# A change to a kernel

A Trainium2 kernel in raw Bass. Each change is traced through the code before it is run; then its result is given, and at the end why.

## The inputs

From the reference program:

~~~python
kernel_name = 'mk_flamingo_gated_d4_seqx_r8_5f686c'
~~~

The reference program's inputs, by name, type and shape:

~~~text
x: float32 [8, 128, 512]
ctx_4096: float32 [8, 128, 512]
mask_BxSxS2_bk0: bool [8, 128, 128]
g_xattn: float32 [4]
g_ffn: float32 [4]
L0_xattn_position_bias: float32 [32, 128, 128]
L0_xattn_ln_weight: float32 [512]
L0_xattn_w_q: float32 [4096, 512]
L0_xattn_w_k: float32 [4096, 512]
L0_xattn_w_v: float32 [4096, 512]
L0_xattn_w_out: float32 [512, 4096]
L0_ffn_W_base: float32 [512, 512]
L0_ffn_b_base: float32 [512]
L0_ffn_W_router: float32 [8, 512]
L0_ffn_A_stack: float32 [8, 16, 512]
L0_ffn_B_stack: float32 [8, 512, 16]
L1_xattn_Wq: float32 [1536, 512]
L1_xattn_Wk: float32 [384, 512]
L1_xattn_Wv: float32 [384, 512]
L1_xattn_Wo: float32 [512, 1536]
L1_ffn_W_base: float32 [512, 512]
L1_ffn_b_base: float32 [512]
L1_ffn_W_gate: float32 [8, 512]
L1_ffn_A: float32 [8, 16, 512]
L1_ffn_B: float32 [8, 512, 16]
L2_xattn_Wq: float32 [512, 512]
L2_xattn_bq: float32 [512]
L2_xattn_Wk: float32 [512, 512]
L2_xattn_bk: float32 [512]
L2_ffn_weight_q: int32 [512, 512]
L2_ffn_scale: float32 [512, 8]
L2_ffn_zp: float32 [512, 8]
L2_ffn_bias: float32 [512]
L3_xattn_Wq: float32 [512, 512]
L3_xattn_bq: float32 [512]
L3_xattn_Wk: float32 [512, 128]
L3_xattn_bk: float32 [128]
L3_xattn_Wv: float32 [512, 128]
L3_xattn_bv: float32 [128]
L3_xattn_Wo: float32 [512, 512]
L3_xattn_bo: float32 [512]
L3_ffn_w_gate: float32 [256, 512]
L3_ffn_s_wgate: float32 [256]
L3_ffn_w_up: float32 [256, 512]
L3_ffn_s_wup: float32 [256]
L3_ffn_w_down: float32 [512, 256]
L3_ffn_s_wdown: float32 [512]
L3_ffn_inv_gate: float32 [512]
L3_ffn_inv_up: float32 [512]
L3_ffn_inv_inter: float32 [256]
~~~

## The kernel

This version passes the check below. Parts that the changes do not touch are left out, as marked.

~~~python
from contextlib import ExitStack
from collections import namedtuple
import concourse.bass as bass
from concourse import mybir
F32 = mybir.dt.float32
F32R = mybir.dt.float32r
BF16 = mybir.dt.bfloat16
U8 = mybir.dt.uint8
U32 = mybir.dt.uint32
I32 = mybir.dt.int32
ALU = mybir.AluOpType
ACT = mybir.ActivationFunctionType
AX_X = mybir.AxisListType.X
P = 128
NB = 8
D = 512
DC = D // P
# ... lines 18 to 23 left out
NHP = H0 // 2
NE, RANK = 8, 16
# ... lines 26 to 34 left out
U3 = 2 * G3
QMAX = 127.0
ROUND = 12582912.0
SWIGLU_LIMIT = 10.0
# ... lines 39 to 45 stand in the diff
STEP_UNITS, STEP_COPIES = K_UNITS + Q_UNITS, K_UNITS + 1
UNITS_0, COPIES_0 = STEP_UNITS + V_UNITS, STEP_COPIES + V_UNITS
UNITS_2, COPIES_2 = 2 * STEP_UNITS + V_UNITS, 2 * STEP_COPIES + V_UNITS
UNITS_ALL = UNITS_0 + (NHP - 1) * STEP_UNITS + (NHP // 2 - 1) * V_UNITS
# ... lines 50 to 62 left out
def steps(eng, body):
    body(step_at(0))
    with eng.Fori(0, NHP // 2 - 2) as it:
        body(Step(2 * it + 1, 1, it + 1, UNITS_0 + STEP_UNITS + UNITS_2 * it, COPIES_0 + STEP_COPIES + COPIES_2 * it))
        body(Step(2 * it + 2, 0, it + 2, UNITS_0 + UNITS_2 + UNITS_2 * it, COPIES_0 + COPIES_2 + COPIES_2 * it))
    for p in range(NHP - 3, NHP):
        body(step_at(p))
PASSES = ((0, 0), (0, 1), (1, 0))
C_PARTS = [(c, slice(h * HT, (h + 1) * HT)) for c in range(2) for h in range(2)] + [(c, slice(0, NB * P)) for c in (2, 3)]
X_ORDER = [b for k in range(NPAIR) for b in (k, k + NPAIR)]
def build(nc, A, out):
    with ExitStack() as ctx:
        sems = {}
        def S(name):
            if name not in sems:
                sems[name] = ctx.enter_context(nc.semaphore(name))
            return sems[name]
        def sb(stack, name, shape, dt=F32):
            return stack.enter_context(nc.sbuf_tensor(name, shape, dt))
        banks2 = [ctx.enter_context(nc.psum_tensor(f"banks{k}", [P, 2, 512], F32)) for k in range(4)]
        def bank(n):
            return banks2[n // 2][:, n % 2, :]
        x_res = sb(ctx, "x_res", [P, NB, D])
        ident = sb(ctx, "ident", [P, P])
        iota8 = sb(ctx, "iota8", [P, NE])
# ... lines 88 to 94 left out
        ctx_a = ExitStack()
        ctx_w = ExitStack()
        c_raw = sb(ctx_w, "c_raw", [P, DC, NB * P])
        ctx_w.close()
# ... lines 99 to 102 left out
        ctx_w = ExitStack()
        stage_o = sb(ctx_w, "stage_o", [P, 7, 2, P])
        ctx_w.close()
        for m in "okqv":
            ctx_w = ExitStack()
            w_raw[m] = sb(ctx_w, f"w_raw_{m}", [P, w_cols[m]])
            ctx_w.close()
            if m == "v":
                ctx_w = ExitStack()
                x_raw = sb(ctx_w, "x_raw", [P, NB, D])
                ctx_w.close()
            if m == "q":
                ctx_w = ExitStack()
                s_last = sb(ctx_w, "s_last", [P, 2, 4, P])
                at_last = [sb(ctx_w, f"at_last{l}", [P, 2, HT], F32R) for l in range(2)]
                ctx_w.close()
            low = sb(ctx_a, f"w_{m}1", [P, w_cols[m]], F32R)
            w_part[m] = [sb(ctx_a, f"w_{m}0", [P, w_cols[m]], F32R), low]
        ctx_w = ExitStack()
        stage_q = sb(ctx_w, "stage_q", [P, 7, 2, P])
        ctx_w.close()
# ... lines 124 to 126 left out
        ctx_w = ExitStack()
        stage_a = sb(ctx_w, "stage_a", [P, 7, 2, P])
        diag = sb(ctx_w, "diag", [P, NB, P])
        ctx_w.close()
# ... lines 131 to 145 left out
        s_at = lambda p, g: (s_last if is_step(p, NHP - 1) and g >= 2 else sA)[:, g % 2]
        at_at = lambda l, p, g: (at_last if is_step(p, NHP - 1) and g < 2 else atT)[l][:, g % 2, :]
# ... lines 148 to 150 left out
        xrs = sb(ctx_a, "xrs", [P, 2, NB])
        ctx_a.close()
        ctx_b = ExitStack()
# ... lines 154 to 160 stand in the diff
        ctx_g = ExitStack()
        cT_lo = sb(ctx_g, "cT_part1", [P, DC, PT2], F32R)
        ctx_g.close()
        v1_lo1 = sb(ctx_f, "v1_part1_1", [P, 2, KV1 * HD1], F32R)
        sb(ctx_f, "cT_lo_rest", [P, DC * PT2 - 2 * KV1 * HD1])
        sb(ctx_f, "f0_rest", [P, 32])
# ... lines 167 to 172 stand in the diff
        sb(ctx_f, "f1_rest", [P, 32])
        ctx_f.close()
        xh = sb(ctx_b, "xh", [P, 2, D], BF16)
# ... lines 176 to 180 left out
        ctx_g = ExitStack()
        tb = {"f0": sb(ctx_g, "tb_f0", [P, D])}
        ctx_g.close()
        k1_lo[2] = sb(ctx_b, "k1_part1_2", [HD1, 2, 2 * P], F32R)
        tb.update({k: sb(ctx_b, "tb_" + k, [P, D]) for k in ("f1", "f2", "x3")})
        ctx_g = ExitStack()
        xn = sb(ctx_g, "xn", [P, 2, D])
        ctx_g.close()
        pT1_lo = sb(ctx_b, "pT1_part1", [P, 2, G1 * P], F32R)
        ctx_g = ExitStack()
        xnT = sb(ctx_g, "xnT", [P, DC, PT2])
        xb = sb(ctx_g, "xb", [P, 2, D])
# ... lines 193 to 198 stand in the diff
        pT1 = sb(ctx_b, "pT1", [P, 2, G1 * P], F32R)
        cTp = sb(ctx_b, "cTp", [P, DC, PT2])
        lg = sb(ctx_b, "lg", [P, 2, NE])
# ... lines 202 to 206 left out
        oh = sb(ctx_b, "oh", [P, 2, 3, NE])
        ctx_g = ExitStack()
        hs = sb(ctx_g, "hs", [P, 2, P])
        hsT = sb(ctx_g, "hsT", [P, 2, P])
        ctx_g.close()
# ... lines 212 to 215 left out
        ctx_1 = ExitStack()
        in_place, raw1 = {}, {}
        for n, cols in (("wq1", H1 * HD1), ("wk1", KV1 * HD1), ("wv1", KV1 * HD1)):
            high_1 = sb(ctx_1, n + "_0", [P, DC, cols], F32R)
            ctx_x = ExitStack()
            raw1[n] = sb(ctx_x, n + "_raw", [P, DC, cols])
            ctx_x.close()
            in_place[n] = [high_1, sb(ctx_1, n + "_1", [P, DC, cols], F32R)]
        wq1, wk1, wv1 = (in_place[n] for n in ("wq1", "wk1", "wv1"))
        wq1_raw, wk1_raw, wv1_raw = (raw1[n] for n in ("wq1", "wk1", "wv1"))
        wo1, wo1_raw = [], []
        for k in range(2):
            high_1 = sb(ctx_1, f"wo1_0_{k}", [P, NCH, D], F32R)
            ctx_x = ExitStack()
            wo1_raw.append(sb(ctx_x, f"wo1_raw_{k}", [P, NCH, D]))
            ctx_x.close()
            wo1.append([high_1, sb(ctx_1, f"wo1_1_{k}", [P, NCH, D], F32R)])
        q1 = sb(ctx_1, "q1", [HD1, 2, G1, PT2], F32R)
        at1_hi = sb(ctx_1, "at1_0", [P, 2 * NCH, PT2], F32R)
        ctx_x = ExitStack()
        at1_raw = sb(ctx_x, "at1_raw", [P, 2 * NCH, PT2])
        ctx_x.close()
# ... lines 238 to 241 left out
        ctx_1.close()
        ctx_2 = ExitStack()
# ... lines 244 to 250 left out
        ctx_g = ExitStack()
        f1p = [sb(ctx_g, f"f1base_{l}", [P, DC, D], F32R) for l in range(2)]
        ctx_g.close()
        ctx_g = ExitStack()
        wg3 = sb(ctx_g, "wg3", [P, DC, 2 * I3])
        wd3 = sb(ctx_g, "wd3", [P, IC3, D])
        ctx_g.close()
# ... lines 258 to 263 left out
        ctx_p = ExitStack()
# ... lines 265 to 270 left out
        zp2 = sb(ctx_p, "zp2", [P, DC, D])
        ctx_x = ExitStack()
        raw2 = {m: sb(ctx_x, f"w{m}2_raw", [P, DC, D]) for m in "kq"}
        ctx_x.close()
        w2 = [sb(ctx_p, f"w2_{l}", [P, DC, D], F32R) for l in range(2)]
# ... lines 276 to 280 left out
        ctx_p.close()
        ctx_p = ExitStack()
# ... lines 283 to 303 left out
        ctx_p.close()
        ctx_2.close()
        ctx_b.close()
# ... lines 307 to 318 left out
        def pairs_split(eng, body, third, fourth, end):
            with eng.Fori(0, NPAIR - 2) as i:
                body(i, False)
            third()
            body(NPAIR - 2, False)
            fourth()
            body(NPAIR - 1, True)
            end()
        nothing = lambda: None
# ... lines 328 to 331 left out
        def _(sp):
            def load(slot, source):
                sp.dma_start(w_raw[slot][:, 0:source.shape[1]], source).then_inc(S(f"w{slot}_ld"), 16)
            def load_bias(n, par):
                if not (isinstance(n, int) and n < 2):
                    sp.wait_ge(S("s_added"), 4 * (n - 1))
# ... lines 338 to 352 left out
            for k, g in enumerate(("g_xattn", "g_ffn")):
# ... lines 354 to 364 left out
            def head_pair(s):
                p, par, turn, units, _ = s
                if is_step(p, NHP - 1):
                    return
                if par == 0:
                    sp.wait_ge(S("pj"), units)
                    if is_step(p, NHP - 2):
# ... lines 372 to 378 left out
                if is_step(p, NHP - 2):
                    load("k", A["w0o"][NHP - 1])
# ... lines 381 to 387 left out
            def load_ffn(f):
                w = ffn[f]
                sp.dma_start(w["ra"][:, :, 0:NE], A[f + "r"]).then_inc(S("ffn_ld"), 16)
                sp.dma_start(w["ra"][:, :, NE:], A[f + "a"]).then_inc(S("ffn_ld"), 16)
                sp.dma_start(w["base"][:], A[f + "base"]).then_inc(S("ffn_ld"), 16)
                sp.dma_start(w["up"][:], A[f + "up"]).then_inc(S("ffn_ld"), 16)
            def load_ctx(i):
                sp.dma_start(cTp[:], A["ctxT"][:, :, bass.ds(i * PT2, PT2)]).then_inc(S("cT_ld"), 16)
            load_ffn("f0")
            for k in ("f0", "f1", "f2", "x3"):
                sp.dma_start(tb[k][:], row(A["b_" + k])).then_inc(S("tb_ld"), 16)
            load_ctx(0)
            sp.wait_ge(S("res"), NB)
            sp.dma_start(wq1_raw[:], A["wq1"]).then_inc(S("wq1_ld"), 16)
            for t, n in ((wk1_raw, "wk1"), (wv1_raw, "wv1")):
                sp.dma_start(t[:], A[n]).then_inc(S("wkv1_ld"), 16)
            def out_weights(n, kv):
                if not (isinstance(n, int) and n == 0):
                    sp.wait_ge(S("wo1_ld"), 16 * n)
                sp.dma_start(wo1_raw[kv % 2][:], A["wo1"][:, NCH * kv:NCH * (kv + 1), :]).then_inc(S("wo1_ld"), 16)
            out_weights(0, 0)
            out_weights(1, 1)
            def next_ctx(n, i):
                sp.wait_ge(S("cT_used"), n)
                load_ctx(i)
            next_ctx(1, 1)
            for i in range(NPAIR):
                for kv, used in ((2, 1), (3, 3), (4, 4), (5, 6)):
                    if i + 1 < NPAIR or kv < KV1:
                        sp.wait_ge(S("x1_out"), 6 * i + used)
                        out_weights(KV1 * i + kv, kv % KV1)
                if i + 2 < NPAIR:
                    next_ctx(i + 2, i + 2)
            sp.wait_ge(S("x1_s"), NB * KV1)
            load_ffn("f1")
            sp.wait_ge(S("res"), NB * (L1X + 1))
# ... lines 424 to 430 left out
            for c in range(DC):
                for h in range(2):
                    g = 2 * c + h
                    for t, n in ((sc2, "sc2"), (zp2, "zp2")):
# ... lines 435 to 439 left out
            def next_ctk(i):
                sp.wait_ge(S("res"), NB * L2X + 2 * i)
# ... lines 442 to 462 left out
        def _(pool):
            pool.memset(neg_half[:], -0.5)
            pool.memset(ident[:], 0.0)
            pool.iota(iota8[:], pattern=[[1, NE]], base=0, channel_multiplier=0, allow_small_or_imprecise_dtypes=True)
            pool.drain()
            pool.affine_select(out=ident[:], in_=ident[:], compare_op=ALU.not_equal, fill=1.0, base=0,
                               pattern=[[-1, P]], channel_multiplier=1).then_inc(S("const_ready"), 1)
            def split(slot, n):
                pool.wait_ge(S(f"w{slot}_hi"), n + PARTS_0[slot])
                pool.tensor_tensor(w_part[slot][1][:], w_raw[slot][:], w_part[slot][0][:].bitcast(F32),
                                   ALU.subtract).then_inc(S(f"w{slot}_lo"), 1)
            for c in range(DC):
                t = slice(c * 2 * P, (c + 1) * 2 * P)
                pool.wait_ge(S("wk_hi"), min(c, 2) + 1)
                pool.tensor_tensor(w_part["k"][1][:, t], w_raw["k"][:, t], w_part["k"][0][:, t].bitcast(F32),
                                   ALU.subtract).then_inc(S("wk_lo"), 1)
            def first_values(c):
                v = V_PARTS[c]
                pool.wait_ge(S("wv_hi"), c + 1)
                pool.tensor_tensor(w_part["v"][1][:, v], w_raw["v"][:, v], w_part["v"][0][:, v].bitcast(F32),
                                   ALU.subtract).then_inc(S("wv_lo"), 1)
# ... lines 484 to 491 left out
            def head_pair(s):
                p, par, turn, _, _ = s
                if is_step(p, NHP - 1):
# ... lines 495 to 498 left out
                if par == 0 and not is_step(p, NHP - 2):
# ... lines 500 to 502 left out
                pool.wait_ge(S("var_ready"), n + 1)
                pool.tensor_tensor(rstd[:, 0:2], ve[:, 0:2], neg_half[:, 0:2], ALU.pow).then_inc(S("rstd_ready"), 1)
            def add_bias(L, i, t, js=(0, 1)):
# ... lines 506 to 511 stand in the diff
                def body(i, last):
                    add_bias(L, i, t)
                    if L != L2F:
# ... lines 515 to 518 left out
            def rest(parts, raw, name, n=1, c0=0, c1=DC):
                pool.wait_ge(S(name + "_hi"), n)
                for c in range(c0, c1):
                    e = pool.tensor_tensor(parts[1][:, c, :], raw[:, c, :], parts[0][:, c, :].bitcast(F32), ALU.subtract)
                if c1 == DC:
                    e.then_inc(S(name + "_lo"), 1)
            def context_rest(n):
                rest(cTpp, cTp, "cT", n + 1)
                pool.drain().then_inc(S("cT_used"), 1)
            def queries_rest(kv):
                k = slice(NCH * P * kv, NCH * P * (kv + 1))
                pool.wait_ge(S("w1_hi"), kv + 1)
                pool.tensor_tensor(wq1[1][:, :, k], wq1_raw[:, :, k], wq1[0][:, :, k].bitcast(F32), ALU.subtract)\
                    .then_inc(S("w1_lo"), 1)
            def x1_first():
                pool.wait_ge(S("xn_ready"), NB * (L0F - 1) + NB)
                queries_rest(0)
            def x1_end():
                pool.wait_ge(S("wkv1_lo"), 2)
                queries_rest(1)
                pool.wait_ge(S("ffn_out"), NB)
# ... lines 540 to 542 left out
            pairs_split(pool, ffn_pool(L0F, tb["f0"]), nothing, x1_first, x1_end)
            def out_rest(i, kv):
                for c in range(NCH):
                    pool.wait_ge(S("w1_hi"), KV1 + NCH * (KV1 * i + kv) + (max(c, 1) if kv == KV1 - 1 else c) + 1)
                    pool.tensor_tensor(wo1[kv % 2][1][:, c, :], wo1_raw[kv % 2][:, c, :],
                                       wo1[kv % 2][0][:, c, :].bitcast(F32), ALU.subtract).then_inc(S("w1_lo"), 1)
            def split_attended(i, kv, b):
                k, t = slice(NCH * (kv % 2), NCH * (kv % 2) + NCH), slice(b * P, (b + 1) * P)
                pool.wait_ge(S("x1_ah"), 4 * (KV1 * i + kv) + 3 + b)
                pool.tensor_tensor(at1[1][:, k, t], at1_raw[:, k, t], at1[0][:, k, t].bitcast(F32),
                                   ALU.subtract).then_inc(S("x1_at"), 1)
            def x1_pool(i, last):
                rsqrt(NPAIR * (L1X - 1) + i + 1)
# ... lines 556 to 561 left out
                        out_rest(i, 3)
                    if kv + 1 < KV1:
                        for b in range(2):
                            split_attended(i, kv, b)
# ... lines 566 to 577 stand in the diff
                context_rest(NPAIR)
            def x2_weights():
                pool.wait_ge(S("xn_ready"), NB * (L1F - 1) + NB)
                rest(wq2, raw2["q"], "wq2")
            pairs_split(pool, ffn_pool(L1F, tb["f1"]), nothing, x2_weights, x2_end)
            rsqrt(NPAIR * (L2X - 1) + 1)
            context_rest(NPAIR + 1)
            def x2_pool(i, last):
                if not last:
# ... lines 587 to 593 stand in the diff
            pool.memset(vbd[:], 0.0)
            pool.drain()
            pool.affine_select(out=kmask[:], in_=kmask[:], compare_op=ALU.is_ge, fill=0.0, base=0,
                               pattern=[[-HALF3, 2], [-HD3, KV3 // 2]], channel_multiplier=1)
            pool.drain()
            pool.affine_select(out=kmask[:], in_=kmask[:], compare_op=ALU.is_ge, fill=0.0, base=HD3 - 1,
# ... lines 600 to 602 left out
            pairs_ahead(pool, ffn_pool(L2F, tb["f2"]))
# ... lines 604 to 617 left out
            for U, i, u in units3:
# ... lines 619 to 635 left out
                if i == 0 and 2 <= u < 2 + DC + IC3:
# ... lines 637 to 639 left out
                    if c < DC:
                        e = pool.tensor_tensor(wg3[:, c, :], wg3[:, c, :], sgu3[:].rearrange("p w n -> p (w n)"), ALU.mult)
                    else:
# ... lines 643 to 649 stand in the diff
            f3_rsqrt(NPAIR - 1)
            for j in range(2):
                for w in range(2):
                    f3_smooth(NPAIR - 1, j, w)
        @block.scalar
        def _(act):
            def context_chunk(c, t=slice(0, NB * P), part=""):
                act.wait_ge(S(f"c{c}{part}_loaded"), 16)
                act.activation(cT[0][:, c, t], c_raw[:, c, t], ACT.Copy).then_inc(S("c_hi"), 1)
            def round_w(slot, n):
                act.wait_ge(S(f"w{slot}_ld"), 16 * (n + 1))
                act.activation(w_part[slot][0][:], w_raw[slot][:], ACT.Copy).then_inc(S(f"w{slot}_hi"), 1)
            def round_part(slot, t):
                act.activation(w_part[slot][0][:, t], w_raw[slot][:, t], ACT.Copy).then_inc(S(f"w{slot}_hi"), 1)
            def store_half(dst, src, done):
                act.wait_ge(S("pj"), done)
                act.activation(dst, src, ACT.Copy).then_inc(S("pj_out"), 1)
# ... lines 667 to 670 left out
            def round_q(n):
                act.wait_ge(S("q_sum"), n + 1)
                act.activation(w_part["q"][0][:], w_raw["q"][:], ACT.Copy).then_inc(S("wq_hi"), 1)
# ... lines 674 to 690 left out
            def rows_high(k):
                t = slice(k * P, (k + 1) * P)
                if k == NPAIR - 1:
                    act.wait_ge(S("xw_ready"), 3 * k + 2)
                    act.activation(xT[0][:, 0:2, :, t], stage[k][:, 0:2], ACT.Copy).then_inc(S("x_prep"), 1)
                    act.wait_ge(S("xw_ready"), 3 * k + 3)
                    act.activation(xT[0][:, 2:, :, t], stage[k][:, 2:], ACT.Copy).then_inc(S("x_prep"), 1)
                    return
                act.wait_ge(S("xw_ready"), 3 * k + 3)
                act.activation(xT[0][:, :, :, t], stage[k][:], ACT.Copy).then_inc(S("x_prep"), 1)
            def diagonal(k):
                for j, b in enumerate((k, k + NPAIR)):
                    e = act.activation(diag[:, b, :], ident[:], ACT.Copy, scale=xrs[:, 1, 2 * k + j:2 * k + j + 1])
# ... lines 704 to 729 left out
            def store_pT(p, g):
                act.wait_ge(S("tp"), 4 * p + g + 1)
                act.activation(pTA[:, g % 2, :], bank(4), ACT.Copy).then_inc(S("pT_ready"), 1)
            def store_at(p, g):
                act.wait_ge(S("pv"), 4 * p + g + 1)
                act.activation(at_at(0, p, g), bank(5), ACT.Copy).then_inc(S("at_hi"), 1)
            def head_pair(s):
                p, par, turn, units, _ = s
                last = is_step(p, NHP - 1)
# ... lines 739 to 744 left out
                if last:
                    store_pT(p, 0)
                    exps(p, 2)
                    store_at(p, 0)
# ... lines 749 to 754 stand in the diff
                    store_at(p, 3)
                    return
                keys(0)
# ... lines 758 to 770 left out
                if par == 0 and not is_step(p, NHP - 2):
# ... lines 772 to 780 left out
            def store_xnT(L, i, js=(0, 1), banks=(0, 1)):
                for j in js:
                    act.wait_ge(S("tr"), NB * (L - 1) + 2 * i + j + 1)
                    src, t = bank(banks[j]).rearrange("p (c t) -> p c t", c=DC), slice(j * P, (j + 1) * P)
                    if L in WHOLE:
                        act.activation(xnT[:, :, t], src, ACT.Copy).then_inc(S("xnT_ready"), 1)
                    if L in PARTS:
                        act.activation(xnTp[0][:, :, t], src, ACT.Copy).then_inc(S("xnT_hi"), 1)
            def high(part, raw, name):
                act.activation(part[:], raw, ACT.Copy).then_inc(S(name + "_hi"), 1)
# ... lines 791 to 795 left out
            def ffn_act(L):
                second = int(L == L1F)
                def body(i, last):
                    for j in range(2):
                        act.wait_ge(S("ffn_top"), NB * second + 2 * i + j + 1)
                        act.activation(e2[:, j, :], m8[:, j, 0:1], ACT.Exp, bias=m8[:, j, 1:2], scale=-1.0)\
                           .then_inc(S("ffn_e2"), 1)
                    for j in range(2):
                        act.wait_ge(S("ffn_hst"), NB * second + 2 * i + j + 1)
                        act.activation(hsT[:, j, :], bank(2 + j)[:, 256:256 + P], ACT.Copy).then_inc(S("ffn_hsT"), 1)
                    store_next(L, i, last)
                return body
            def x1_act(i, last):
                for c in range(NCH):
                    act.wait_ge(S("k1_mm"), NCH * i + c + 1)
                    src = bank(2 + c).rearrange("p (s b t) -> p b s t", s=2, b=2)
                    act.activation(k1[:, c].rearrange("p b (s t) -> p b s t", s=2), src[0:HD1], ACT.Copy)
                    act.activation(k1[c * BLK:(c + 1) * BLK, G1 - 1].rearrange("p b (s t) -> p b s t", s=2), src[HD1:P],
                                   ACT.Copy).then_inc(S("k1_ready"), 1)
                def queries(kv, c0, c1):
                    act.wait_ge(S("q1_mm"), 8 * i + 2 * kv + c0 // 2 + 1)
                    src = bank(6 + c0 // 2).rearrange("p (c t) -> p c t", c=2)
                    act.activation(q1[:, kv % 2, c0:c1, :], src[0:HD1, 0:c1 - c0], ACT.Copy, scale=float(HD1) ** -0.5)
                    for c in range(c0, c1):
                        e = act.activation(q1[c * BLK:(c + 1) * BLK, kv % 2, G1 - 1, :], src[HD1:P, c - c0], ACT.Copy,
# ... lines 821 to 830 left out
                def probsT(kv, b):
                    for t in range(2):
                        act.wait_ge(S("x1_tp"), 2 * (8 * i + 2 * kv + b) + t + 1)
                        act.activation(pT1[:, t, :], bank(t), ACT.Copy).then_inc(S("x1_pT_hi"), 1)
                def out_high(kv, c0=0, c1=NCH):
                    if c0 == 0:
                        act.wait_ge(S("wo1_ld"), 16 * (KV1 * i + kv + 1))
                    for c in range(c0, c1):
                        act.activation(wo1[kv % 2][0][:, c, :], wo1_raw[kv % 2][:, c, :], ACT.Copy)\
# ... lines 840 to 844 left out
                def attended(kv, b, heads=True, rest=True):
                    src, t = bank(2 + 2 * b).rearrange("p (h t) -> p h t", h=G1), slice(b * P, (b + 1) * P)
                    c0 = NCH * (kv % 2)
                    if heads:
                        act.wait_ge(S("x1_pv"), 8 * i + 2 * kv + b + 1)
                        act.activation(at1_raw[0:HD1, c0:c0 + NCH, t], src[0:HD1, 0:NCH], ACT.Copy)
                    if rest:
                        for c in range(NCH):
                            e = act.activation(at1_raw[HD1:P, c0 + c, t], src[c * BLK:(c + 1) * BLK, G1 - 1], ACT.Copy)
                        e.then_inc(S("x1_ah"), 1)
                def attended_high(kv, b):
                    k, t = slice(NCH * (kv % 2), NCH * (kv % 2) + NCH), slice(b * P, (b + 1) * P)
                    act.activation(at1[0][:, k, t], at1_raw[:, k, t], ACT.Copy).then_inc(S("x1_ah"), 1)
# ... lines 858 to 887 left out
                else:
                    act.wait_ge(S("ffn_ld"), 128)
# ... lines 890 to 902 left out
            def x2_act(i, last):
# ... lines 904 to 908 left out
                for j in range(2):
                    act.wait_ge(S("x2_tp"), 2 * i + j + 1)
                    act.activation(pT2[:, j, :], bank(2 + j)[:, 0:P], ACT.Copy).then_inc(S("x2_pT"), 1)
# ... lines 912 to 954 left out
            def f3_input(i):
                for j in range(2):
                    for w in range(2):
                        act.wait_ge(S("f3_tr"), 4 * i + 2 * j + w + 1)
                        act.activation(qTs[:, w, :, j * P:(j + 1) * P], bank(2 * j + w).rearrange("p (c t) -> p c t", c=DC),
                                       ACT.Copy, bias=-ROUND).then_inc(S("f3_qT"), 1)
# ... lines 961 to 971 left out
            def x1_queries(kv):
                k = slice(NCH * P * kv, NCH * P * (kv + 1))
                act.activation(wq1[0][:, :, k], wq1_raw[:, :, k], ACT.Copy).then_inc(S("w1_hi"), 1)
# ... lines 975 to 1028 left out
        def _(pe):
# ... lines 1030 to 1096 left out
            def out_product(p, b, dst, start=True, stop=True):
                w = wo_final if is_step(p, NHP - 1) else wo_
                if b == 0:
                    pe.wait_ge(S("at_lo"), 4 * p + 3)
                    if is_step(p, NHP - 1):
                        pe.wait_ge(S("wk_lo"), NHP + DC)
# ... lines 1103 to 1113 left out
            def head_pair(s):
# ... lines 1115 to 1167 left out
                if last:
# ... lines 1169 to 1175 left out
                    pe.wait_ge(S("s_added"), 4 * p + 1)
                    scores(2)
                    begin(5, 1)
                    pe.wait_ge(S("s_added"), 4 * p + 2)
# ... lines 1180 to 1187 left out
                    pe.wait_ge(S("s_added"), 4 * p + 4)
# ... lines 1189 to 1196 left out
                    for b, dst in enumerate((0, 1, 6, 7)):
# ... lines 1198 to 1244 left out
            def wait_parts(L, i, j):
                pe.wait_ge(S("xnT_lo"), NB * PARTS[L] + 2 * i + j + 1)
            def split_product(dst, w, x, c0=0, c1=DC):
                for c in range(c0, c1):
                    for n, (l, r) in enumerate(PASSES):
                        mm = pe.matmul(dst, w(l, c), x(r, c), start=c == 0 and n == 0,
# ... lines 1251 to 1257 stand in the diff
                        for c in range(DC):
                            mm = pe.matmul(bank(2 + j)[:, 0:NE + P], xnT[:, c, j * P:(j + 1) * P], w["ra"][:, c, :],
                                           start=c == 0, stop=c == DC - 1)
                        mm.then_inc(S("ffn_ra"), 1)
# ... lines 1262 to 1277 stand in the diff
                    turn_next(L, i, last)
                    for j in range(2):
                        pe.wait_ge(S("ffn_hsT"), NB * second + 2 * i + j + 1)
                        pe.matmul(bank(4 + j), hsT[:, j, :], w["up"][:], start=False, stop=True).then_inc(S("ffn_out"), 1)
                pe.wait_ge(S("ffn_ld"), 64 * (second + 1))
                pairs_ahead(pe, body)
            def x1_pe(i, last):
                wait_parts(L1X, i, 1)
                for s, t in ((1, xnTp), (0, cTpp)):
                    if s == 0:
                        pe.wait_ge(S("cT_lo"), i + 1)
                    for n in range(NCH):
                        if s == 1 and n == 2:
                            pe.wait_ge(S("res"), NB * L1X)
# ... lines 1292 to 1295 left out
                def queries(kv, k0, k1, c0=0, c1=DC):
                    for k in range(k0, k1):
                        n = (NCH * kv + k) * P
                        mm = split_product(bank(6 + k // 2)[:, (k % 2) * PT2:(k % 2 + 1) * PT2],
                                           lambda l, c: wq1[l][:, c, n:n + P], lambda r, c: xnTp[r][:, c, :], c0, c1)
                        if k > 0 and c1 == DC:
                            mm.then_inc(S("q1_mm"), 1)
                pe.wait_ge(S("res"), NB * L1X + 2 * i)
                pe.wait_ge(S("w1_lo"), 1)
                queries(0, 0, NCH)
                for s, t in enumerate((cTpp, xnTp)):
# ... lines 1307 to 1312 left out
                def scores(kv, b):
                    q, k = (q1[:, kv % 2], q1_lo[:, kv % 2]), (k1[:, kv], k1_lo[kv])
                    for h in range(G1):
# ... lines 1316 to 1319 left out
                        for n, (l, r) in enumerate(PASSES):
                            mm = pe.matmul(bank(2 + 2 * b + h // 2)[:, (h % 2) * PT2:(h % 2 + 1) * PT2],
                                           q[l][:, h, b * P:(b + 1) * P], k[r][:, b, :], start=n == 0,
                                           stop=n == len(PASSES) - 1)
# ... lines 1324 to 1343 left out
                def project(kv, b, c0=0, c1=NCH):
# ... lines 1345 to 1349 left out
                    for c in range(c0, c1):
                        for n, (l, r) in enumerate(PASSES):
                            mm = pe.matmul(bank(6 + b), at1[l][:, NCH * k + c, b * P:(b + 1) * P], wo1[k][r][:, c, :],
                                           start=k == 0 and c == 0 and n == 0,
                                           stop=k == 1 and c == NCH - 1 and n == len(PASSES) - 1)
# ... lines 1355 to 1398 left out
            def x2_queries(i):
                wait_parts(L2X, i, 1)
                x2_product(wq2, xnTp, 2, "q2_mm")
            def x2_pe(i, last):
                turn_next(L2X, i, last)
                pe.wait_ge(S("k2_ready"), 4 * i + 4)
                pe.wait_ge(S("res"), NB * L2X + 2 * i)
# ... lines 1406 to 1426 left out
            def f2_pe(i, last):
                for j in range(2):
                    wait_parts(L2F, i, j)
                    pe.wait_ge(S("res"), NB * L2F + 2 * i + j - 1)
# ... lines 1431 to 1591 left out
            turn_xn(L0F, 0)
            ffn_pe(L0F, "f0")
            pe.wait_ge(S("wkv1_lo"), 2)
            pairs_ahead(pe, x1_pe)
            ffn_pe(L1F, "f1")
            pe.wait_ge(S("wq2_lo"), 1)
            x2_queries(0)
            pe.wait_ge(S("wk2_lo"), 1)
# ... lines 1600 to 1610 stand in the diff
            for i in range(NPAIR - 1):
                f3_turn(i + 1)
                f3_gate_up(i + 1, 0)
# ... lines 1614 to 1631 left out
        def _(dve):
            dve.sem_inc(S("at_lo"), 1)
            dve.sem_inc(S("o_added"), 2)
            def weight_sums(n):
# ... lines 1636 to 1639 left out
                dve.tensor_tensor(w[:, WS3], w[:, W11], w[:, WS3], ALU.subtract)
                dve.tensor_tensor(w[:, WS2], w[:, WS1], w[:, W11], ALU.subtract)
                dve.drain()
                dve.tensor_tensor(w[:, WS4], w[:, W12], w[:, WS2], ALU.subtract).then_inc(S("q_sum"), 1)
            for n, (c, t) in enumerate(C_PARTS):
                dve.wait_ge(S("c_hi"), n + 1)
                dve.tensor_tensor(cT[1][:, c, t], c_raw[:, c, t], cT[0][:, c, t].bitcast(F32),
                                  ALU.subtract).then_inc(S("c_lo"), 1)
# ... lines 1648 to 1664 left out
            def x_apply(n):
                dve.wait_ge(S("a_rstd"), n + 1)
                for k in range(n * NPAIR, (n + 1) * NPAIR):
                    b = X_ORDER[k]
                    dve.tensor_scalar(x_res[:, b, :], x_res[:, b, :], mv[:, k, 0:1], xrs[:, 0, k:k + 1], ALU.subtract,
# ... lines 1670 to 1676 left out
            def rows_sums(k):
# ... lines 1678 to 1684 left out
                dve.tensor_tensor(x[:, XT1], x[:, XT3], x[:, X11], ALU.subtract)
                dve.drain()
                dve.tensor_tensor(x[:, XT3], x[:, X22], x[:, XT3], ALU.subtract)
                dve.tensor_tensor(x[:, XT2], x[:, X22], x[:, XT1], ALU.subtract)
                dve.drain()
                dve.tensor_tensor(x[:, XT4], x[:, XT2], x[:, X21], ALU.subtract).then_inc(S("xw_ready"), 1)
            def rows_low(k, part=0, s0=0, s1=7):
                t = slice(k * P, (k + 1) * P)
                dve.wait_ge(S("x_prep"), NPAIR + k + part + 1)
                dve.tensor_tensor(xT[1][:, s0:s1, :, t], stage[k][:, s0:s1], xT[0][:, s0:s1, :, t].bitcast(F32),
                                  ALU.subtract).then_inc(S("x_split"), 1)
# ... lines 1696 to 1701 left out
            dve.tensor_tensor(w_part["q"][1][:], w_raw["q"][:], w_part["q"][0][:].bitcast(F32),
                              ALU.subtract).then_inc(S("wq_lo"), 1)
# ... lines 1704 to 1738 left out
            def ln_apply(n, b0):
# ... lines 1740 to 1742 left out
                for j in range(2):
                    dve.tensor_scalar(xn[:, j, :], x_res[:, b0 + j, :], mv[:, j, 0:1], rstd[:, j:j + 1],
                                      ALU.subtract, ALU.mult).then_inc(S("xn_ready"), 1)
            def head_pair(s):
                p, par, turn, units, copies = s
                first, last, gated = is_step(p, 0), is_step(p, NHP - 1), is_step(p, NHP - 2)
                def scores(g):
# ... lines 1750 to 1753 left out
                    dve.tensor_tensor(s_at(p, g), bank(2 + h).rearrange("p (t k) -> p t k", t=4),
                                      pbias[:, par, h, :].unsqueeze(1).to_broadcast([P, 4, P]), ALU.add)\
                       .then_inc(S("s_added"), 1)
# ... lines 1757 to 1771 left out
                def rest(g):
                    dve.wait_ge(S("at_hi"), 4 * p + g + 1)
                    dve.tensor_tensor(at_at(1, p, g), bank(5), at_at(0, p, g).bitcast(F32), ALU.subtract)\
                       .then_inc(S("at_lo"), 1)
# ... lines 1776 to 1856 left out
            def part_lo(L, i, j):
                if L in PARTS:
                    dve.wait_ge(S("xnT_hi"), NB * PARTS[L] + 2 * i + j + 1)
                    t = slice(j * P, (j + 1) * P)
                    dve.tensor_tensor(xnTp[1][:, :, t], bank(j).rearrange("p (c t) -> p c t", c=DC),
                                      xnTp[0][:, :, t].bitcast(F32), ALU.subtract).then_inc(S("xnT_lo"), 1)
# ... lines 1863 to 1868 left out
            def ffn_dve(L, gate, scaling):
                second = int(L == L1F)
                def body(i, last):
                    next_stats(i)
                    for j in range(2):
                        dve.wait_ge(S("ffn_ra"), NB * second + 2 * i + j + 1)
# ... lines 1875 to 1883 left out
                    dve.wait_ge(S("ffn_e2"), NB * second + 2 * i + 2)
# ... lines 1885 to 1903 left out
                    if last and L == L0F:
                        for n, (w, raw) in enumerate(((wk1, wk1_raw), (wv1, wv1_raw))):
                            dve.wait_ge(S("wkv1_hi"), n + 1)
                            dve.tensor_tensor(w[1][:], raw[:], w[0][:].bitcast(F32), ALU.subtract).then_inc(S("wkv1_lo"), 1)
                    next_lo(L, i, last)
                    for j in range(2):
                        dve.wait_ge(S("ffn_out"), NB * second + 2 * i + j + 1)
                        dve.wait_ge(S("xb_ready"), NB * second + 2 * i + j + 1)
# ... lines 1912 to 1916 left out
            def x1_dve(i, last):
# ... lines 1918 to 1929 left out
                for c in range(NCH):
# ... lines 1931 to 1934 left out
                    dve.tensor_tensor(by_set(k1_lo[G1 - 1][t]), src[HD1:P], by_set(k1[t, G1 - 1].bitcast(F32)),
                                      ALU.subtract).then_inc(S("k1_lo"), 1)
                queries_lo(0, 0, 2)
                queries_lo(0, 2, NCH)
                for s in range(2):
                    for b in range(2):
# ... lines 1941 to 1943 left out
                        dve.tensor_tensor(v1_lo[b][:, s, :], bank(2 + 2 * b + s)[:, 0:KV1 * HD1], v1[:, b, s, :].bitcast(F32),
                                          ALU.subtract).then_inc(S("v1_ready"), 1)
# ... lines 1946 to 1985 left out
                def last_attended(b):
                    k, t = slice(NCH, 2 * NCH), slice(b * P, (b + 1) * P)
                    dve.wait_ge(S("x1_ah"), 4 * (KV1 * i + KV1 - 1) + 2 * b + 2)
                    dve.tensor_tensor(at1[1][:, k, t], at1_raw[:, k, t], at1[0][:, k, t].bitcast(F32),
                                      ALU.subtract).then_inc(S("x1_at"), 1)
# ... lines 1991 to 2039 left out
            def f3_apply(i):
                dve.wait_ge(S("f3_rstd"), i + 1)
                for j in range(2):
                    dve.tensor_scalar(xh[:, j, :], x_res[:, 2 * i + j, :], mv[:, 2 + j, 0:1], rstd[:, 2 + j:3 + j],
                                      ALU.subtract, ALU.mult).then_inc(S("f3_xh"), 1)
# ... lines 2045 to 2059 left out
            def x3_dve():
# ... lines 2061 to 2088 left out
                def split_weights(c):
                    dve.wait_ge(S("f3_ws"), c + 2)
                    if c < DC:
                        dve.tensor_copy(wg3p[0][:, c, :], wg3[:, c, :]).then_inc(S("wf_hi"), 1)
# ... lines 2093 to 2097 left out
                    if c == IC3 - 1:
                        e.then_inc(S("wf_lo"), 1)
# ... lines 2100 to 2224 left out
            def f3_products(i):
                for j in range(2):
                    dve.wait_ge(S("f3_out"), 2 * i + j + 1)
# ... lines 2228 to 2233 stand in the diff
            dve.wait_ge(S("wkq2_ld"), 64)
            dve.tensor_scalar(bq2[:], bq2[:], float(D) ** -0.5, None, ALU.mult).then_inc(S("scaled"), 1)
            def f2_offsets():
                dve.wait_ge(S("f2_ld"), 16 * (1 + 4 * DC))
                for c in range(DC):
                    dve.tensor_tensor(zp2[:, c, :], w2q[:, c, :], zp2[:, c, :], ALU.subtract)
            def f2_scales():
                dve.drain()
                for c in range(DC):
                    dve.tensor_tensor(zp2[:, c, :], zp2[:, c, :], sc2[:, c, :], ALU.mult)
                dve.drain().then_inc(S("scaled"), 1)
            next_stats(0)
            next_apply(L2X, 0)
# ... lines 2247 to 2253 left out
            pairs_split(dve, f2_dve, nothing, nothing, nothing)
# ... lines 2255 to 2295 left out
def kernel(**inputs):
# ... lines 2297 to 2304 left out
    def head_blocks(w):
        w = w.reshape(NHP, 2, P, 2, 2, P).transpose(0, 5, 1, 3, 4, 2).reshape(NHP, P, 4, 2 * P)
        return w[:, :, [0, 1, 3, 2]].reshape(NHP, P, 8 * P)
    def heads(w):
        return w.reshape(NHP, 2 * P, DC, P).transpose(0, 3, 2, 1).reshape(NHP, P, DC * 2 * P)
    def head_quads(w):
        return w.reshape(NHP // 2, 4 * P, DC, P).transpose(0, 3, 2, 1).reshape(NHP // 2, P, DC * 4 * P)
# ... lines 2312 to 2321 left out
    arrays = {
# ... lines 2323 to 2325 left out
        "pbias": I["L0_xattn_position_bias"].reshape(NHP, 2, P, P), "ln_w": columns(I["L0_xattn_ln_weight"]),
        "w0q": head_blocks(I["L0_xattn_w_q"]), "w0k": heads(I["L0_xattn_w_k"]), "w0v": head_quads(I["L0_xattn_w_v"]),
        "w0o": I["L0_xattn_w_out"].T.reshape(NHP, 2, P, D).transpose(0, 2, 1, 3).reshape(NHP, P, 2 * D),
        "f0r": chunks(I["L0_ffn_W_router"].T), "f0a": chunks(I["L0_ffn_A_stack"].reshape(NE * RANK, D).T),
        "f0base": chunks(I["L0_ffn_W_base"].T), "f0up": I["L0_ffn_B_stack"].transpose(0, 2, 1).reshape(NE * RANK, D),
        "b_f0": I["L0_ffn_b_base"],
        "f1r": chunks(I["L1_ffn_W_gate"].T), "f1a": chunks(I["L1_ffn_A"].reshape(NE * RANK, D).T),
# ... lines 2333 to 2356 left out
~~~

## The check

Each version is built for the chip and then run in the instruction-level simulator with its race detector on. The run must end, and the outputs must be finite and agree with the reference within bounds. A version can fail by a data race, a semaphore race, a deadlock, NaN or inf, wrong values, a read of memory that it has not written, or a refusal by the build. The simulator fills memory that was never written with NaN and refuses most reads of bytes that still belong to an earlier tile.

## Change 1, to the kernel above

~~~diff
--- before.py
+++ after.py
@@ -39,7 +39,7 @@
 NGROUP = 64
 L0F, L1X, L1F, L2X, L2F, L3X, L3F = range(1, 8)
 WHOLE = {L0F: 0, L1F: 1, L3X: 2}
-PARTS = {L1X: 0, L1F: 1, L2X: 2, L2F: 3}
+PARTS = {L0F: 0, L1X: 1, L1F: 2, L2X: 3, L2F: 4}
 BUSY = 13
 BUSY_END = 6
 Q_UNITS, K_UNITS, V_UNITS = 7, 4, NB
@@ -154,7 +154,8 @@
         ctx_f = ExitStack()
         ffn = {}
         ctx_g = ExitStack()
-        ffn["f0"] = dict(base=sb(ctx_g, "f0base", [P, DC, D]), ra=sb(ctx_g, "f0ra", [P, DC, NE + NE * RANK]),
+        sb(ctx_g, "f0_parts", [P, DC * D])
+        ffn["f0"] = dict(ra=sb(ctx_g, "f0ra", [P, DC, NE + NE * RANK]),
                          up=sb(ctx_g, "f0up", [P, D]))
         ctx_g.close()
         xnTp = [sb(ctx_f, f"xnT_part{l}", [P, DC, PT2], F32R) for l in range(2)]
@@ -167,6 +168,9 @@
         ctx_g = ExitStack()
         ffn["f1"] = dict(base=sb(ctx_g, "f1base", [P, DC, D]), ra=sb(ctx_g, "f1ra", [P, DC, NE + NE * RANK]),
                          up=sb(ctx_g, "f1up", [P, D]))
+        ctx_g.close()
+        ctx_g = ExitStack()
+        f0_hi = sb(ctx_g, "f0base_0", [P, DC, D], F32R)
         ctx_g.close()
         q1_lo = sb(ctx_f, "q1_part1", [HD1, 2, G1, PT2], F32R)
         k1_lo = {kv: sb(ctx_f, f"k1_part1_{kv}", [HD1, 2, 2 * P], F32R) for kv in (0, 1)}
@@ -193,6 +197,12 @@
         ctx_g.close()
         ctx_g = ExitStack()
         cTpp = [sb(ctx_g, "cT_part0", [P, DC, PT2], F32R), cT_lo]
+        ctx_g.close()
+        ctx_g = ExitStack()
+        ffn["f0"]["base"] = sb(ctx_g, "f0base", [P, DC, D])
+        ctx_g.close()
+        ctx_g = ExitStack()
+        f0p = [f0_hi, sb(ctx_g, "f0base_1", [P, DC, D], F32R)]
         ctx_g.close()
         v1_lo = [sb(ctx_b, "v1_part1_0", [P, 2, KV1 * HD1], F32R), v1_lo1]
         sb(ctx_b, "cT_rest", [P, DC * PT2 - 2 * KV1 * HD1])
@@ -506,6 +516,12 @@
                 for j in js:
                     pool.wait_ge(S("res"), NB * L + 2 * i + j - 1)
                     pool.tensor_tensor(xb[:, j, :], x_res[:, 2 * i + j, :], t[:], ALU.add).then_inc(S("xb_ready"), 1)
+            def base_rest(parts, raw, n):
+                pool.wait_ge(S("wf_hi"), n)
+                for c in range(DC):
+                    pool.tensor_tensor(parts[1][:, c, :], raw[:, c, :], parts[0][:, c, :].bitcast(F32),
+                                       ALU.subtract).then_inc(S("wf_lo"), 1)
+            base_rest(f0p, ffn["f0"]["base"], 1)
             rsqrt(0)
             pool.wait_ge(S("tb_ready"), 1)
             def ffn_pool(L, t):
@@ -566,12 +582,7 @@
                 if not last:
                     context_rest(i + 1)
             pairs_ahead(pool, x1_pool)
-            def base_rest():
-                pool.wait_ge(S("wf_hi"), 1)
-                for c in range(DC):
-                    pool.tensor_tensor(f1p[1][:, c, :], ffn["f1"]["base"][:, c, :], f1p[0][:, c, :].bitcast(F32),
-                                       ALU.subtract).then_inc(S("wf_lo"), 1)
-            base_rest()
+            base_rest(f1p, ffn["f1"]["base"], 2)
             def x2_end():
                 pool.wait_ge(S("xn_ready"), NB * (L1F - 1) + NB + 2)
                 rest(wk2, raw2["k"], "wk2")
@@ -587,7 +598,7 @@
                     rsqrt(NPAIR * (L2X - 1) + i + 2)
                 if not (isinstance(i, int) and i + 2 >= NPAIR):
                     context_rest(NPAIR + i + 2)
-            pairs_split(pool, x2_pool, lambda: rest(w2, zp2, "wf", 2), nothing, nothing)
+            pairs_split(pool, x2_pool, lambda: rest(w2, zp2, "wf", 3), nothing, nothing)
             rsqrt(NPAIR * (L2F - 1) + 1)
             pool.wait_ge(S("res"), NB * (L2X + 1))
             pool.memset(kmask[:], 1.0)
@@ -643,7 +654,7 @@
                         e = pool.tensor_tensor(wd3[:, c - DC, :], wd3[:, c - DC, :], sd3[:], ALU.mult)
                     e.then_inc(S("f3_ws"), 1)
                 if i == 1 and u < DC:
-                    pool.wait_ge(S("wf_hi"), u + 3)
+                    pool.wait_ge(S("wf_hi"), u + 4)
                     e = pool.tensor_tensor(wg3p[1][:, u, :], wg3[:, u, :], wg3p[0][:, u, :].bitcast(F32), ALU.subtract)
                     if u == DC - 1:
                         e.then_inc(S("wf_lo"), 1)
@@ -749,6 +760,8 @@
                     store_pT(p, 1)
                     exps(p, 3)
                     store_at(p, 1)
+                    act.wait_ge(S("ffn_ld"), 64)
+                    act.activation(f0p[0][:], ffn["f0"]["base"][:], ACT.Copy).then_inc(S("wf_hi"), 1)
                     store_pT(p, 2)
                     store_at(p, 2)
                     store_pT(p, 3)
@@ -1251,7 +1264,7 @@
                                        stop=c == DC - 1 and n == len(PASSES) - 1)
                 return mm
             def ffn_pe(L, f):
-                w, second = ffn[f], int(L == L1F)
+                w, parts, second = ffn[f], (f0p, f1p)[L == L1F], int(L == L1F)
                 def body(i, last):
                     for j in range(2):
                         wait_xnT(L, i, j)
@@ -1262,16 +1275,12 @@
                     for j in range(2):
                         pe.wait_ge(S("res"), NB * L + 2 * i + j - 1)
                         t = slice(j * P, (j + 1) * P)
-                        if second:
-                            wait_parts(L, i, j)
+                        wait_parts(L, i, j)
                         for c in range(DC):
-                            if second:
-                                if j == 0:
-                                    pe.wait_ge(S("wf_lo"), c + 1)
-                                for n, (l, r) in enumerate(PASSES):
-                                    pe.matmul(bank(4 + j), xnTp[l][:, c, t], f1p[r][:, c, :], start=c == 0 and n == 0, stop=False)
-                            else:
-                                pe.matmul(bank(4 + j), xnT[:, c, t], w["base"][:, c, :], start=c == 0, stop=False)
+                            if j == 0:
+                                pe.wait_ge(S("wf_lo"), DC * second + c + 1)
+                            for n, (l, r) in enumerate(PASSES):
+                                pe.matmul(bank(4 + j), xnTp[l][:, c, t], parts[r][:, c, :], start=c == 0 and n == 0, stop=False)
                     for j in range(2):
                         pe.wait_ge(S("ffn_hs"), NB * second + 2 * i + j + 1)
                         pe.transpose(bank(2 + j)[:, 256:256 + P], hs[:, j, :], ident[:]).then_inc(S("ffn_hst"), 1)
@@ -1600,11 +1609,11 @@
             pe.wait_ge(S("res"), NB * L2X)
             x2_keys(0, range(DC))
             pairs_ahead(pe, x2_pe)
-            pe.wait_ge(S("wf_lo"), DC + 1)
+            pe.wait_ge(S("wf_lo"), 2 * DC + 1)
             pairs_ahead(pe, f2_pe)
             pe.wait_ge(S("x3_ld"), 7 * 16)
             x3_pe()
-            pe.wait_ge(S("wf_lo"), DC + 3)
+            pe.wait_ge(S("wf_lo"), 2 * DC + 3)
             f3_gate_up(0, 0)
             f3_gate_up(0, 1)
             pe.wait_ge(S("res"), NB * L3F)
@@ -2228,6 +2237,8 @@
                     dve.scalar_tensor_tensor(out=x_res[:, 2 * i + j, :], in0=bank((2 if i == NPAIR - 1 else 6) + j),
                                              scalar=isc[:, i, j:j + 1],
                                              in1=x_res[:, 2 * i + j, :], op0=ALU.mult, op1=ALU.add).then_inc(S("res"), 1)
+            for j in range(2):
+                part_lo(L0F, 0, j)
             ffn_dve(L0F, 4, 2.0)
             pairs_ahead(dve, x1_dve)
             ffn_dve(L1F, 5, 1.0)
~~~

### Trace

1. Hunks in order.
- `PARTS` gains `L0F: 0`, so every later index rises by one. It scales waits on `xnT_hi` and `xnT_lo`.
- f0's `base` leaves the start of `ctx_f`; a placeholder `f0_parts` (8192 B) stands there.
- `f0_hi` (8192 B) is laid over `f1base`.
- `f0base` and `f0base_1` are allocated in two short stacks right after `cT_part0`.
- Pool gets `base_rest(f0p, ..., 1)` before `rsqrt(0)`. The f1 call uses `wf_hi` 2, f2 uses 3, and layer 3 uses `u + 4`.
- Act copies `f0base` to `f0p[0]` in the last head pair.
- PE's L0F base product becomes three passes over `xnTp` and `f0p`. The `wf_lo` waits become `DC * second + c + 1`, `2 * DC + 1` and `2 * DC + 3`.
- DVE calls `part_lo(L0F, 0, j)` before `ffn_dve(L0F, ...)`.

2. Semaphore `wf_hi`. Act now gives 1 for f0 in the last head pair, then the old ones follow: f1 makes 2, f2 makes 3, and the layer-3 chunk u makes u + 4. All Pool waits moved by one. `wf_lo`: f0 gives 4 and f1 gives 4, total 8. `rest(w2, ...)` gives 1, total 9 = 2·4 + 1. Layer 3 gives 2, total 11 = 2·4 + 3. PE in L1F waits 4 + c + 1 = 5..8. The printed counts agree.

3. Semaphores `xnT_hi` and `xnT_lo`. In L0F `store_xnT` now increments `xnT_hi` once per block, since L0F is in both `WHOLE` and `PARTS`: 8 in all. L1X then starts at 8, and `NB * PARTS[L1X]` = 8. Is the low half of pair 0 missing? The added `part_lo(L0F, 0, j)` supplies it, waiting for 1 and 2. Pairs 1 to 3 come from `next_lo(L, i, last)`, whose body is left out. PE waits 2i + j + 1: 1, 2 for the first pair, and 7, 8 for the last.

4. Can the next pair's transposes overwrite banks 0 and 1 while DVE reads them? PE passes `wait_parts(L, i, j)` for both j before `turn_next`, so DVE's read is finished. Can Act overwrite `xnTp[0]` while PE reads it? Act waits on `tr` of the next pair, issued after the base matmuls, and the Trainium skill's tensor engine page says matmuls complete in program order. Both are ordered.

5. Space at the start of `ctx_f`. `xnTp` is 2 · 4096 = 8192 B, exactly `f0_parts`. f0's ra and up are 2176 + 2048 = 4224 B, followed by `f0_hi` over `f1base`. `xnTp` now lives during L0F and no longer overlays f0base. `f0_hi` shares bytes with `q1_lo`, which DVE writes only after x1's query products, themselves after PE's L0F work. `f1` loads only after `x1_s`. That part holds.

6. Is the Act write to `f0_hi` in the last head pair early, over a live layer-0 buffer? It waits for `S("ffn_ld")` at 64, the full count of the four f0 loads. The guard before `load_ffn("f0")` and the layout of `ctx_a` are left out, so this point stays undecided. The operands are legal: SBUF in, SBUF F32R out.

7. Where do `f0base` and `f0base_1` lie? After `pT1_lo` a stack opens at some offset X.
- `xnT` takes [X, X+4096): DC·PT2·4 = 4·256·4.
- `xb` takes [X+4096, X+8192): 2·512·4. The stack closes.
- `cT_part0` then starts at X and closes.
- `f0base`, 8192 B, starts at X and closes.
- `f0base_1`, 8192 B, starts at X and closes.

The permanent `v1_part1_0` follows at X, then `cT_rest`, which together fill DC·PT2·4 = 4096 B, then `pT1`. So `f0base_1` covers exactly `xnT` (chunks c = 0, 1) and `xb` (j = 0 is chunk 2, j = 1 is chunk 3). Raw over low is an in-place elementwise split, harmless by itself. The question is whether `xnT` and `xb` are live while `f0base_1` is.

8. Lives in L0F. PE reads `parts[r][:, c, :]` with r = 1 (pass (0, 1)) in every pair, i = 0..3, so `f0base_1` must last the whole of L0F. `xnT` is written there by Act (`act.activation(xnT[:, :, t], ...)`, since L0F is in `WHOLE`) and read by PE in the ra product. `xb` is written by Pool: `pool.tensor_tensor(xb[:, j, :], x_res[...], t[:], ALU.add)`. Both overlap with the life of `f0base_1`.

9. Order for `xnT` in pair 0. Pool runs `base_rest` and then `rsqrt(0)`. `rstd` leads DVE to `xn`, then PE's transposes, then Act. So Act's `xnT` write comes after Pool's low halves, and PE's base read comes after `xnT_ready`. That is ordered, but chunks 0 and 1 of the low weights now hold transposed rows, of order 1 instead of small remainders. PE multiplies `xnTp[0]` with them, so the result would be finite and wrong.

10. Order for `xb` in pair 0. Pool's `add_bias(L, 0, t)` waits on `res` ≥ 7 for j = 0 and 8 for j = 1, then writes `xb` and increments `xb_ready`. PE's base product for j = 0 waits on `res` ≥ 7, `xnT_lo` and `wf_lo` ≥ 3 before it reads `f0base_1[:, 2, :]`. `wf_lo` comes from `base_rest`, before `add_bias` on Pool. The `xnT_lo` chain passes through Pool only at `rsqrt(0)`, also before it. `xb_ready` is waited on by DVE, not by these PE reads. In the other direction, no printed Pool wait before `add_bias` covers PE's base matmuls of pair 0. Pool's write of bytes [X+4096, X+6144) and PE's read of them are unordered. The same holds for j = 1 and chunk 3.

11. Later pairs. In pair 1 Pool waits on `res` ≥ 9 + j and writes `xb` again, and PE waits on the same `res` values and reads chunks 2 and 3 again. The pattern repeats up to i = 3. So the race does not depend on one trip.

12. Could the two names land on distinct bytes? The passing code's own sizes (`cT_lo_rest`, `cT_rest`, `f0_rest`, 32 floats making 4096 + 128 = 4224) rest on a closed stack giving back its bytes, so no.

13. Weighing. The counters and the `xnTp` ordering hold. The placement of `f0base_1` over `xnT` and `xb` does not: it gives an unordered Pool write against a PE read on every schedule, and clobbered low weights as well. With the race detector on, the race in pair 0 of L0F should be reported before any output comparison. The clobbered values would be the second-ranked symptom. Forecast: a data race between Pool's `xb` write and PE's read of `f0base_1`.

Verdict before the run: it fails with a data race (chance of passing: 4 in 100).

### Result

The version read memory that it had not written, or went out of bounds.

~~~text
RuntimeError: Attempt to read data for sbuf tensor f0base_1 (id: 91) accessed memory that's potentially conflicting with
  - xnT (line 81, 
~~~

## Trying a fix

Steps 7 to 9 found this fault. The message names `f0base_1` (id 91) as the tensor read and `xnT` (line 81) as the conflict, then is cut. The low weights need 8192 B clear of both `xnT` and `xb` throughout L0F.

~~~diff
--- before.py
+++ after.py
@@ -172,4 +172,5 @@
         ctx_g = ExitStack()
         f0_hi = sb(ctx_g, "f0base_0", [P, DC, D], F32R)
+        f0_lo = [sb(ctx_g, "f0base_1_0", [P, DC // 2, D], F32R)]
         ctx_g.close()
         q1_lo = sb(ctx_f, "q1_part1", [HD1, 2, G1, PT2], F32R)
@@ -202,10 +203,12 @@
         ffn["f0"]["base"] = sb(ctx_g, "f0base", [P, DC, D])
         ctx_g.close()
-        ctx_g = ExitStack()
-        f0p = [f0_hi, sb(ctx_g, "f0base_1", [P, DC, D], F32R)]
-        ctx_g.close()
         v1_lo = [sb(ctx_b, "v1_part1_0", [P, 2, KV1 * HD1], F32R), v1_lo1]
         sb(ctx_b, "cT_rest", [P, DC * PT2 - 2 * KV1 * HD1])
         pT1 = sb(ctx_b, "pT1", [P, 2, G1 * P], F32R)
+        ctx_g = ExitStack()
+        f0_lo.append(sb(ctx_g, "f0base_1_1", [P, DC // 2, D], F32R))
+        ctx_g.close()
+        f0_part = lambda l, c: f0_lo[c // 2][:, c % 2, :] if l else f0_hi[:, c, :]
+        f1_part = lambda l, c: f1p[l][:, c, :]
         cTp = sb(ctx_b, "cTp", [P, DC, PT2])
         lg = sb(ctx_b, "lg", [P, 2, NE])
@@ -407,5 +410,4 @@
             for k in ("f0", "f1", "f2", "x3"):
                 sp.dma_start(tb[k][:], row(A["b_" + k])).then_inc(S("tb_ld"), 16)
-            load_ctx(0)
             sp.wait_ge(S("res"), NB)
             sp.dma_start(wq1_raw[:], A["wq1"]).then_inc(S("wq1_ld"), 16)
@@ -421,4 +423,6 @@
                 sp.wait_ge(S("cT_used"), n)
                 load_ctx(i)
+            sp.wait_ge(S("ffn_out"), NB)
+            load_ctx(0)
             next_ctx(1, 1)
             for i in range(NPAIR):
@@ -520,7 +524,7 @@
                 pool.wait_ge(S("wf_hi"), n)
                 for c in range(DC):
-                    pool.tensor_tensor(parts[1][:, c, :], raw[:, c, :], parts[0][:, c, :].bitcast(F32),
+                    pool.tensor_tensor(parts(1, c), raw[:, c, :], parts(0, c).bitcast(F32),
                                        ALU.subtract).then_inc(S("wf_lo"), 1)
-            base_rest(f0p, ffn["f0"]["base"], 1)
+            base_rest(f0_part, ffn["f0"]["base"], 1)
             rsqrt(0)
             pool.wait_ge(S("tb_ready"), 1)
@@ -583,5 +587,5 @@
                     context_rest(i + 1)
             pairs_ahead(pool, x1_pool)
-            base_rest(f1p, ffn["f1"]["base"], 2)
+            base_rest(f1_part, ffn["f1"]["base"], 2)
             def x2_end():
                 pool.wait_ge(S("xn_ready"), NB * (L1F - 1) + NB + 2)
@@ -762,5 +766,5 @@
                     store_at(p, 1)
                     act.wait_ge(S("ffn_ld"), 64)
-                    act.activation(f0p[0][:], ffn["f0"]["base"][:], ACT.Copy).then_inc(S("wf_hi"), 1)
+                    act.activation(f0_hi[:], ffn["f0"]["base"][:], ACT.Copy).then_inc(S("wf_hi"), 1)
                     store_pT(p, 2)
                     store_at(p, 2)
@@ -1265,5 +1269,5 @@
                 return mm
             def ffn_pe(L, f):
-                w, parts, second = ffn[f], (f0p, f1p)[L == L1F], int(L == L1F)
+                w, parts, second = ffn[f], (f0_part, f1_part)[L == L1F], int(L == L1F)
                 def body(i, last):
                     for j in range(2):
@@ -1281,5 +1285,5 @@
                                 pe.wait_ge(S("wf_lo"), DC * second + c + 1)
                             for n, (l, r) in enumerate(PASSES):
-                                pe.matmul(bank(4 + j), xnTp[l][:, c, t], parts[r][:, c, :], start=c == 0 and n == 0, stop=False)
+                                pe.matmul(bank(4 + j), xnTp[l][:, c, t], parts(r, c), start=c == 0 and n == 0, stop=False)
                     for j in range(2):
                         pe.wait_ge(S("ffn_hs"), NB * second + 2 * i + j + 1)
~~~

Low chunks 0 and 1 take 4096 B of the 4224 B under `f1ra` and `f1up`. Chunks 2 and 3 take the 4096 B of `cTp`, whose first load now waits for `ffn_out` at 8. The peak does not grow. Left-out Act code waiting on `cT_ld` before its last `ffn_hsT` would deadlock, though `cT_part0` over `xnT` makes that unlikely. Left-out layer-0 tiles under the new halves are the other risk. Chance of passing: 72 in 100.

The patched version passed the check.

The run confirms the patch, though not on a chip. It cures the fault: the low halves leave the bytes of `xnT` and `xb`, while the three passes stay. It gives up the early load of `cTp`, which now waits for the whole of L0F. That no left-out Act code blocks on `cT_ld` was a guess, and the run ended without a deadlock. That no live layer-0 tile lies under the new halves also rested on left-out lines, and the check reported no conflict there. Raw `f0base` still shares both tiles, safely, since Pool reads it before `rsqrt(0)`.

## Why change 1 failed

The check's own rule decides: it refuses most reads of bytes that belong to another tile, and this one among them. PE's base product holds the only printed reads of `f0base_1`, and the first of them is in pass (0, 1) with c = 0. Before the change `f0base` stood at the start of `ctx_f`, clear of `xnT` and `xb`, and L0F read no low part. By the code's layout, a chip would multiply by transposed rows instead of low weight parts and give wrong values.

The trace in hindsight. Steps 7 to 9 reached the cause. Step 13 ranked it wrongly: "the race in pair 0 of L0F should be reported before any output comparison", with "clobbered values" second. It weighed the clobber only as a wrong output, although the check refuses most reads of bytes that belong to another tile.

Step 9 had already shown this write and read to be ordered, so nothing in the order could avoid the refusal. The loop `for c in range(DC)` with `PASSES` reaches low chunk 0 in its second matmul, ahead of chunks 2 and 3, where step 10 placed the race. That order was printed and not used.

The `xb` race of step 10 follows from the printed waits, but no run reported it. The patched version does not have it, since low chunks 2 and 3 lie under `cTp` instead. The counts in steps 2, 3, 5 and 7 hold on a recount.

To carry over. When a change lays a tensor over bytes of buffers that are written during its life, compare the lifetimes and take the first read after the overwrite. If write and read are ordered, this check refuses most such reads themselves, before output values matter.
